# A change to a kernel

A Trainium2 kernel in raw Bass. Each change is traced through the code before it is run; then its result is given, and at the end why.

## The inputs

From the reference program:

~~~python
kernel_name = 'mk_vit_tower_d1_tok_img768_r4_859951'
~~~

The reference program's inputs, by name, type and shape:

~~~text
x: float32 [16, 3, 112, 112]
L0_tok_conv_w: float32 [192, 3, 16, 16]
L0_tok_conv_b: float32 [192]
L0_tok_pos_table: float32 [1024, 192]
L0_attn_W_Q: float32 [12, 192, 64]
L0_attn_b_Q: float32 [12, 64]
L0_attn_W_K: float32 [12, 192, 64]
L0_attn_b_K: float32 [12, 64]
L0_attn_W_V: float32 [12, 192, 64]
L0_attn_b_V: float32 [12, 64]
L0_attn_W_O: float32 [12, 64, 192]
L0_attn_b_O: float32 [192]
L0_ffn_gate_w: float32 [8, 192]
L0_ffn_w13: float32 [8, 1024, 192]
L0_ffn_w2: float32 [8, 192, 512]
L0_ffn_norm_w: float32 [8, 192]
~~~

## The kernel

This version passes the check below. Parts that the changes do not touch are left out, as marked.

~~~python
from contextlib import ExitStack
import numpy as np
import concourse.bass as bass
from concourse import mybir
IMAGES, CHANNELS, SIDE, PATCH = 16, 3, 112, 16
PER_SIDE = SIDE // PATCH
TOK = PER_SIDE * PER_SIDE
D = 192
DA, DR = 128, 64
HEADS, DH = 12, 64
QKV = HEADS * DH
HP = HEADS // 2
EXPERTS, TOPK, HID = 8, 2, 512
N = IMAGES * TOK
CAP = -(-5 * TOPK * N // (4 * EXPERTS))
GRID = 32
PT = 2 * TOK
PAIRS = IMAGES // 2
PH = 4
SLOT = 64
EVEN = TOK + 1
KC = CHANNELS * PATCH * PATCH // 128
STRIDE = 256
EROWS = (CAP + 1) // 2
EC = 2 * EROWS
JT = HID // 128
# ... lines 27 to 32 stand in the diff
FAR = float(1 << 20)
LN_EPS, RMS_EPS = 1e-5, 1e-6
RMS_GAIN, RMS_BIAS = 1.0 + RMS_EPS / 4, LN_EPS * RMS_EPS / 4
IGNORE = -100000.0
def vit_block(nc, patches, conv_w, w_qkv, w_o, w13, w2, by_column, by_row, before, masking, blank, zeros, numbers, places, out):
    f32, f32r, bf16, u32 = mybir.dt.float32, mybir.dt.float32r, mybir.dt.bfloat16, mybir.dt.uint32
    ALU, ACT, AX = mybir.AluOpType, mybir.ActivationFunctionType, mybir.AxisListType
    slots = nc.dram_tensor("slots", [EXPERTS * STRIDE, XW], f32, kind="Internal").ap()
    parts = nc.dram_tensor("parts", [TOPK * N + EXPERTS * STRIDE, D], f32, kind="Internal").ap()
    with ExitStack() as ctx:
        def sb(name, shape, dt=f32):
            return ctx.enter_context(nc.sbuf_tensor(name, shape, dt))
        def sem(name):
            return ctx.enter_context(nc.semaphore(name))
# ... lines 47 to 51 left out
        ident = columns[:, 0:128]
        bq, bk, bv = (columns[:, 128 + w * HP:128 + (w + 1) * HP] for w in range(3))
        gatew = columns[0:D // 2, 128 + 3 * HP:128 + 3 * HP + 2 * EXPERTS].rearrange("q (c e) -> q c e", c=2)
        gains = columns[:, 128 + 3 * HP + 2 * EXPERTS:128 + 3 * HP + 4 * EXPERTS].rearrange("q (e c) -> q e c", c=2)
# ... lines 56 to 58 left out
        tno = rowwise[:, 3 * D + TOPK * EXPERTS:].rearrange("q (p k c) -> q p k c", k=TOPK, c=2)
        earlier = sb("earlier", [PT, PT], bf16)
# ... lines 61 to 73 left out
        kT = sb("kT", [128, HP, PH, 2, TOK])
# ... lines 75 to 79 left out
        sm = sb("sm", [128, 2, HEADS, TOK])
# ... lines 81 to 87 left out
        h2 = sb("h2", [PT, PH, D])
        h2T = sb("h2T", [D // 2, 2, PT])
        stats2 = sb("stats2", [PT, 2, 6])
        mv2 = sb("mv2", [PT, 2, 2])
        ve2 = sb("ve2", [PT, 2, 2])
# ... lines 93 to 99 stand in the diff
        both = sb("both", [PT, PAIRS, EXPERTS], bf16)
        seen = sb("seen", [PT, EXPERTS], bf16)
        gap = sb("gap", [PT, 2])
        ratio = sb("ratio", [PT, 2])
        picked = sb("picked", [PT, 2, TOPK, EXPERTS])
        place = sb("place", [PT, 2, TOPK])
        far = sb("far", [PT, 2, TOPK])
        first = sb("first", [PT, 2, TOPK])
        slotf = sb("slotf", [PT, 2, TOPK])
        slot = sb("slot", [PT, PH, TOPK], u32)
        wsum = sb("wsum", [PT, 2])
        share = sb("share", [PT, 2, TOPK])
        csum = sb("csum", [PT, 2])
        slotw = sb("slotw", [PT, 2, TOPK])
# ... lines 114 to 123 stand in the diff
        raw13 = [raw[:, j * 2 * W13:(j + 1) * 2 * W13] for j in range(2)]
        wsp = wqkv[:].rearrange("q w s c n -> q (w s c n)")[:, 0:8 * W13].rearrange("q (j s c n) -> q j s c n", j=2, s=2, c=2)
        cwe = sb("cwe", [EROWS, EXPERTS, 2])
        toke = sb("toke", [EROWS, EXPERTS, 2], u32)
        zeA = sb("zeA", [128, 2, 2, EC], f32r)
        zeR = sb("zeR", [128, 2, EC], f32r)
        tokens_row = sb("tokens_row", [EROWS, N])
        member = sb("member", [EROWS, len(ONCHIP), N], f32r)
        yo = sb("yo", [EROWS, len(ONCHIP), 2, D], f32r)
        xflat = xp[:].rearrange("p a c t -> p (a c t)")
        w2s = xflat[:, 0:2 * JT * D].rearrange("p (j t d) -> p j t d", j=2, t=JT)
        xe = xflat[:, 2 * JT * D:2 * JT * D + 4 * XW].rearrange("p (j r d) -> p j r d", j=2, r=2)
        vflat = v[:].rearrange("p a n -> p (a n)")
        hT = vflat[:, 0:2 * JT * EC].rearrange("p (j t n) -> p j t n", j=2, t=JT)
# ... lines 138 to 144 stand in the diff
        ld_x = [sem(f"ld_x{p}") for p in range(PH)]
        ld_qkv = [sem(f"ld_qkv{w}") for w in range(3)]
        ld_w = [sem(f"ld_w{j}") for j in range(2)]
        ld_d = [sem(f"ld_d{j}") for j in range(2)]
        ld_e = [sem(f"ld_e{j}") for j in range(2)]
        y_zeroed, all_zeroed, filler_ready = (sem(x) for x in ("y_zeroed", "all_zeroed", "filler_ready"))
        conv_done, yt_done, v_done, qk_done = (sem(x) for x in ("conv_done", "yt_done", "v_done", "qk_done"))
        s_done, pt_done, z_done, wo_done = (sem(x) for x in ("s_done", "pt_done", "z_done", "wo_done"))
        h2t_done, lg_done, before_done = (sem(x) for x in ("h2t_done", "lg_done", "before_done"))
        h_ready, mv_ready, rstd_ready, y_ready, hb_ready = (sem(x) for x in ("h_ready", "mv_ready", "rstd_ready", "y_ready", "hb_ready"))
        yhi_ready, ylo_ready, v_ready, q_ready = (sem(x) for x in ("yhi_ready", "ylo_ready", "v_ready", "q_ready"))
        k_ready, whi_ready, wlo_first, wlo_ready = (sem(x) for x in ("k_ready", "whi_ready", "wlo_first", "wlo_ready"))
        sm_ready, exp_ready, p_ready = (sem(x) for x in ("sm_ready", "exp_ready", "p_ready"))
        pt_ready, z_ready = (sem(x) for x in ("pt_ready", "z_ready"))
        h2_ready, mv2_ready, scale2_ready, index_ready = (sem(x) for x in ("h2_ready", "mv2_ready", "scale2_ready", "index_ready"))
        h2T_ready, row_ready, bscale_ready = (sem(x) for x in ("h2T_ready", "row_ready", "bscale_ready"))
        bvx_ready, bo_done, bo_ready = (sem(x) for x in ("bvx_ready", "bo_done", "bo_ready"))
        both_ready, gap_ready, ratio_ready = (sem(x) for x in ("both_ready", "gap_ready", "ratio_ready"))
        before_read, slot_ready, seen_ready, base_ready = (sem(x) for x in ("before_read", "slot_ready", "seen_ready", "base_ready"))
# ... lines 164 to 174 stand in the diff
        CA = KC // 2
        SOON = 2
        FIRST, LAST = range(PH), range(PH, PAIRS)
        EARLY = PH + 2
# ... lines 179 to 183 left out
        STEPS = range(-2, PAIRS + 2)
        def in_pairs(p):
            return 0 <= p < PAIRS
        def gate_bank(p):
# ... lines 188 to 193 stand in the diff
            return (s + PH + 1,) if -1 <= s < 3 else ()
        def quarter(t, b):
            n = PAIRS // QUARTERS
            return t[b * n * PT:(b + 1) * n * PT, :].rearrange("(p q) d -> q p d", q=PT)
# ... lines 198 to 200 left out
        def all_sent(engine):
            for j in range(2):
                for r in range(2):
                    engine.wait_ge(sent[j][r], 16 * (EXPERTS // 2 - 1))
# ... lines 205 to 211 stand in the diff
                sp.dma_start(raw13[j], w13[e]).then_inc(ld_w[j], 16)
            def load_w2(e, j):
                sp.dma_start(w2s[:, j], w2[e]).then_inc(ld_d[j], 16)
            def load_slots(e, j):
                sp.dma_start(xe[:, j], slots[bass.ds(e * STRIDE, STRIDE), :].rearrange("(p two) d -> p two d", two=2)).then_inc(ld_e[j], 16)
            sp.dma_start(convw[:, 0:CA], conv_w[:, 0:CA]).then_inc(ld_conv[0], 16)
            sp.dma_start(xp[:, 0], patches[0]).then_inc(ld_x[0], 16)
            sp.dma_start(convw[:, CA:KC], conv_w[:, CA:KC]).then_inc(ld_conv[1], 16)
            for p in FIRST[1:]:
                sp.dma_start(xp[:, p], patches[p]).then_inc(ld_x[p], 16)
            for p in FIRST:
                if p < 3:
                    sp.dma_start(raw[:, p * 2 * QKV:(p + 1) * 2 * QKV], w_qkv[p]).then_inc(ld_qkv[p], 16)
                sp.wait_ge(conv_done, p + 1)
                sp.dma_start(xp[:, p], patches[PH + p]).then_inc(ld_x[p], 16)
            sp.dma_start(wo[:], w_o).then_inc(ld_wo, 16)
            for e in range(EXPERTS):
                sp.dma_start(slots[e * STRIDE:(e + 1) * STRIDE, :], blank[e * STRIDE:(e + 1) * STRIDE, :]).then_inc(zeroed, 16)
            sp.dma_start(parts[0:TOPK * N, :].rearrange("(q n) d -> q (n d)", q=LAID), zeros).then_inc(zeroed, 16)
            sp.wait_ge(wlo_ready, 3)
            for j in range(2):
                load_w13(j, j)
            sp.wait_ge(conv_done, PAIRS)
            for j in range(2):
                load_w2(j, j)
            sp.dma_start(tokens_row[:], numbers).then_inc(ld_numbers, 16)
            sp.dma_start(places_row[:].rearrange("q e n -> q (e n)"), places).then_inc(ld_places, 16)
            sp.wait_ge(elo_ready, 1)
# ... lines 240 to 246 stand in the diff
                for k in range(TOPK):
                    sp.wait_ge(scattered[a][k], 16 * PAIRS // 2)
            for e in range(NEAR):
                sp.wait_ge(et_done, e + 1)
                load_slots(e + 2, e)
                if e == 0:
                    for near in range(NEAR):
                        sp.dma_start(late[:, near], slots[bass.ds(near * STRIDE, EC), D:XW].rearrange("(p two) d -> p two d", two=2)).then_inc(ld_late, 16)
            sp.wait_ge(elo_ready, 2)
            load_w13(3, 1)
            for e in range(EXPERTS - 2):
                j = e % 2
                if e >= NEAR:
                    sp.wait_ge(elo_ready, e + 1)
# ... lines 261 to 278 left out
        def _(pe):
            mm = nc.tensor.matmul
            def conv(p, chunks=range(KC)):
# ... lines 282 to 287 left out
                for c in chunks:
                    if p == 0 and c % CA == 0:
                        pe.wait_ge(ld_conv[c // CA], 16)
                    last = mm(ps[0:PT, conv_bank(p), 0:D], xp[:, p % PH, c, :], convw[:, c, :], start=(c == 0), stop=(c == KC - 1))
                if KC - 1 in chunks:
                    last.then_inc(conv_done, 1)
            def transpose_y(p):
                bank = yt_bank(p)
# ... lines 296 to 305 left out
            def values(p):
# ... lines 307 to 311 left out
                for j in range(2):
# ... lines 313 to 318 left out
                    last = mm(o, yR[:, q, :], wqkv[:, 2, 1, 1, c], start=False, stop=True)
# ... lines 320 to 346 left out
            def scores(p):
# ... lines 348 to 355 left out
                for hp in range(HP):
                    if p % PH == 0:
                        pe.wait_ge(k_ready, HP * (p // PH) + max(hp + 1, 4))
                    for i in range(2):
                        c = (hp % 3) * PT + i * TOK
                        for a in range(2):
                            r = slice(DH * a, DH * (a + 1))
                            last = mm(ps[r, hp // 3, c:c + TOK], qT[r, hp, p % PH, i, :], kT[r, hp, p % PH, i, :], start=False, stop=(hp % 3 == 2 and i == 1))
                last.then_inc(s_done, 1)
            def transpose_p(p):
                pe.wait_ge(p_ready, p + 1)
                pe.wait_ge(v_ready, p + 1)
                for hp in range(HP):
                    last = nc.tensor.transpose(ps[:, 2 + hp // 3, (hp % 3) * 128:(hp % 3 + 1) * 128],
                                               prob[:, p % 2, 2 * hp:2 * hp + 2].rearrange("p a t -> p (a t)"), ident[:])
                last.then_inc(pt_done, 1)
            def outputs(p):
# ... lines 373 to 375 left out
                for hp in range(HP):
                    for i in range(2):
                        r = slice(SLOT * i, SLOT * (i + 1))
                        for a in range(2):
                            hd = 2 * hp + a
                            last = mm(ps[DH * a:DH * (a + 1), 4 + i, hp * TOK:(hp + 1) * TOK], v[r, p % PH, DH * hd:DH * (hd + 1)], probT[r, hp, a, :],
                                      start=True, stop=True)
                last.then_inc(z_done, 1)
            def project(p, some=range(HP)):
# ... lines 385 to 389 left out
                for c in some:
                    last = mm(ps[0:PT, wo_bank(p), 0:D], zs[:, p % 2, c, :], wo[:, c, :], start=(c == 0), stop=(c == HP - 1))
                if HP - 1 in some:
                    last.then_inc(wo_done, 1)
            def transpose_h2(p):
                pe.wait_ge(h2_ready, p + 1)
                for c in range(2):
                    last = nc.tensor.transpose(ps[0:D // 2, 6, 256 + c * PT:256 + (c + 1) * PT], h2[:, p % PH, c * D // 2:(c + 1) * D // 2], ident[0:PT, 0:PT])
                last.then_inc(h2t_done, 1)
            def logits(p):
# ... lines 400 to 404 left out
                for c in range(2):
                    last = mm(ps[0:PT, gate_bank(p), 256:256 + EXPERTS], h2T[:, c, :], gatec[:, c, :], start=(c == 0), stop=(c == 1))
# ... lines 407 to 416 left out
            def bias_values():
# ... lines 418 to 422 left out
                for c in range(2):
                    last = mm(ps[0:D // 2, 7, 256:256 + EXPERTS], mean[:], gatew[:, c, :], start=(c == 0), stop=(c == 1))
                last.then_inc(bo_done, 1)
            def keep_busy(n, bank):
                for _ in range(n):
                    mm(ps[:, bank, :], filler[:, 0:128], filler[:], start=True, stop=True)
# ... lines 429 to 455 left out
            for s in STEPS:
# ... lines 457 to 485 left out
                if s == PAIRS:
                    keep_busy(2, 3)
                    logits(PAIRS - 1)
                if in_pairs(s - 2):
                    count_before(s - 2)
# ... lines 491 to 497 stand in the diff
            def transpose_x(e, j):
                for r in range(2):
                    c = r * EROWS
                    nc.tensor.transpose(ps[:, j, c:c + EROWS], xe[0:EROWS, j, r, 0:DA], ident[0:EROWS, 0:EROWS])
                    last = nc.tensor.transpose(ps[0:DR, j, EC + c:EC + c + EROWS], xe[0:EROWS, j, r, DA:D], ident[0:EROWS, 0:EROWS])
# ... lines 503 to 529 stand in the diff
                        pe.wait_ge(ye_ready, 2 * (e - 1) + r + 1)
                    for jt in range(JT):
# ... lines 532 to 565 stand in the diff
                if i == 0:
                    pe.wait_ge(zelo_ready, EXPERTS)
                    pe.wait_ge(hT_ready, JT * (EXPERTS - 1) + 2)
                for p in range(PAIRS):
                    o = ps[0:PT, p // 2, (p % 2) * D:(p % 2 + 1) * D]
                    mm(o, member[:, i, p * PT:(p + 1) * PT], yo[:, i, 0, :], start=(i == 0 and p % 2 == 0), stop=False)
                    last = mm(o, member[:, i, p * PT:(p + 1) * PT], yo[:, i, 1, :], start=False, stop=(i == len(ONCHIP) - 1 and p % 2 == 1))
                    if i == len(ONCHIP) - 1 and p % 2:
                        last.then_inc(combined, 1)
# ... lines 575 to 584 stand in the diff
            down(EXPERTS - 1)
            for i in range(1, len(ONCHIP)):
                combine(i)
        @block.scalar
        def _(act):
            A = nc.scalar.activation
# ... lines 591 to 594 left out
            def y_hi(p):
                act.wait_ge(yt_done, p + 1)
                q, bank = p % PH, yt_bank(p)
                A(yA[:, 0, q, :].rearrange("q (i s) -> q i s", i=2)[:, :, 0:TOK], ps[:, bank, 0:PT].rearrange("q (i t) -> q i t", i=2), ACT.Copy)
                A(yR[0:DR, q, :].rearrange("q (i s) -> q i s", i=2)[:, :, 0:TOK], ps[0:DR, bank, 128:128 + PT].rearrange("q (i t) -> q i t", i=2),
                  ACT.Copy).then_inc(yhi_ready, 1)
            def queries_keys(half, some):
                for n in some:
# ... lines 603 to 605 left out
                    if not w:
                        A(qT[:, hp].rearrange("q a i s -> q (a i) s")[:, :, 0:TOK], o[:, :, 0:TOK], ACT.Identity,
                          bias=bq[:, hp:hp + 1]).then_inc(q_ready, 1)
# ... lines 609 to 617 left out
            def weigh_second(p):
                act.wait_ge(gap_ready, p + 1)
                if p >= 2:
                    act.wait_ge(slot_ready, p - 1)
                act.wait_ge(scale2_ready, p + 1)
                A(ratio[:, p % 2:p % 2 + 1], gap[:, p % 2:p % 2 + 1], ACT.Exp, scale=scale2[:, p % PH, 0:1]).then_inc(ratio_ready, 1)
            def exponentials(p):
# ... lines 625 to 627 left out
                A(prob[:, p % 2, :, 0:TOK], sm[:, p % 2], ACT.Exp, scale=DH ** -0.5).then_inc(exp_ready, 1)
            def values(p):
                act.wait_ge(v_done, p + 1)
                A(v[:, p % PH, :].rearrange("r (j n) -> r j n", j=2), ps[:, 2:4, 0:384], ACT.Copy).then_inc(v_ready, 1)
            def outputs(p):
                act.wait_ge(z_done, p + 1)
                if p >= 2:
                    act.wait_ge(wo_done, p - 1)
                A(zs[:, p % 2].rearrange("q h (i t) -> q i h t", i=2), ps[:, 4:6, 0:HP * TOK].rearrange("q i (h t) -> q i h t", t=TOK), ACT.Copy).then_inc(z_ready, 1)
            def rows(p):
# ... lines 638 to 652 stand in the diff
                    act.wait_ge(lg_done, p)
                A(h2T[:], ps[0:D // 2, 6, 256:256 + 2 * PT].rearrange("q (c t) -> q c t", c=2), ACT.Copy).then_inc(h2T_ready, 1)
            def bases_of(p):
                act.wait_ge(bscale_ready, p + 1)
                A(base[:, p, :], h2[:, p % PH, :], ACT.Identity, scale=bscale[:, p % PH, 0:1], bias=bscale[:, p % PH, 1:2]).then_inc(base_ready, 1)
            def split_hi(e, c):
# ... lines 659 to 661 left out
                A(wsp[:, j, 0, c, :], raw13[j][:, c * W13:(c + 1) * W13], ACT.Copy).then_inc(ehi_ready, 1)
# ... lines 663 to 674 left out
            for s in range(-2, PAIRS):
# ... lines 676 to 679 left out
                if in_pairs(s - 2):
                    rows(s - 2)
# ... lines 682 to 685 left out
                if s == PH - 2:
                    y_hi(PAIRS - 1)
                if s == PAIRS - 1:
# ... lines 689 to 694 stand in the diff
                    weigh_second(s - 2)
                if in_pairs(s - 3):
                    bases_of(s - 3)
                if PH - 1 <= s < PAIRS - 2:
                    split_hi((s - PH + 1) // 2, (s - PH + 1) % 2)
                if s == PAIRS - 1:
                    split_hi(1, 1)
                if s == PH - 2:
# ... lines 703 to 721 stand in the diff
                if e >= 1:
                    act.wait_ge(hT_ready, JT * (e - 1) + jt + 1)
                A(sg[:, jt, :], ps[:, 2 + jt, 0:EC], ACT.Silu).then_inc(sg_ready, 1)
            def weigh(e):
                j = e % 2
                act.wait_ge(toke_ready, e + 1)
                for r in range(2):
                    act.wait_ge(down_done, 2 * e + r + 1)
                    if (e, r) in ONCHIP:
                        A(yo[:, ONCHIP.index((e, r)), 0, :], ps[0:EROWS, 6 + r, 0:D], ACT.Copy, scale=cwe[:, e, r:r + 1]).then_inc(yohi_ready, 1)
                        continue
# ... lines 733 to 739 stand in the diff
            for e in range(EXPERTS - 2):
                for jt in range(JT):
                    silu(e + 1, jt)
                    if jt < 2:
# ... lines 744 to 750 stand in the diff
            for jt in range(JT):
                silu(EXPERTS - 1, jt)
            weigh(EXPERTS - 1)
        @block.gpsimd
        def _(pool):
            P = nc.gpsimd
            P.memset(filler[:], 0.0).then_inc(filler_ready, 1)
            P.memset(mhalf[:], -0.5)
            P.memset(yA[:].bitcast(f32), 0.0)
            P.memset(yR[:].bitcast(f32), 0.0).then_inc(y_zeroed, 1)
            P.memset(qT[:], 0.0)
            P.memset(prob[:], 0.0)
            P.memset(row[:], 0.0)
# ... lines 764 to 790 left out
            def scales2_last():
# ... lines 792 to 796 left out
                P.tensor_scalar(shift2[:, q, 0], mv2[:, :, 0], -1.0, 0.0, ALU.mult, ALU.add).then_inc(pool_seq, 1)
                pool.wait_ge(pool_seq, n + 3)
                P.tensor_tensor(scale2[:, q, :], ve2[:], mhalf[:, None, :].to_broadcast([PT, 2, 2]), ALU.pow).then_inc(pool_seq, 1)
                n += 4
                pool.wait_ge(pool_seq, n)
                P.tensor_tensor(shift2[:, q, 1], shift2[:, q, 0], scale2[:, q, 1], ALU.mult).then_inc(scale2_ready, 2)
            def biased(p):
                pool.wait_ge(y_ready, p + 1)
                pool.wait_ge(bo_ready, 1)
                P.tensor_tensor(h[:, p, :], h[:, p, :], bo[:], ALU.add).then_inc(hb_ready, 1)
            def scatter(p):
                pool.wait_ge(row_ready, p + 1)
                pool.wait_ge(slot_ready, p + 1)
# ... lines 810 to 816 stand in the diff
            for s in range(-1, PAIRS):
                for p in embedded(s - 1):
                    norm(p)
                if in_pairs(s):
                    biased(s)
                if in_pairs(s - 3):
                    scatter(s - 3)
                if in_pairs(s - 1) and s < PAIRS - 1:
                    scales2(s - 1)
# ... lines 826 to 835 stand in the diff
                for r in range(2):
                    if (e, r) in ONCHIP:
                        continue
                    pool.wait_ge(toke_ready, e + 1)
                    pool.wait_ge(ye_ready, 2 * e + r + 1)
                    P.indirect_dma_start(parts, bass.IndirectOffsetOnAxis(toke[:, e, r:r + 1], 0), ye[0:EROWS, e % 2, r, :], None,
                                         bounds_check=TOPK * N + EXPERTS * STRIDE - 1, oob_is_err=True).then_inc(sent[e % 2][r], 16)
        @block.vector
        def _(dve):
            V = nc.vector
            n = 0
            def mark(ins):
                nonlocal n
                n += 1
                ins.then_inc(dve_seq, 1)
                return n
            def then(ins):
                dve.wait_ge(dve_seq, mark(ins))
# ... lines 854 to 864 left out
            def y_lo(p):
                dve.wait_ge(yhi_ready, p + 1)
                q, bank = p % PH, yt_bank(p)
# ... lines 868 to 945 left out
            def share_out(r, halves):
                a = r % 2
                dve.wait_ge(dve_seq, halves)
                return mark(V.tensor_scalar(share[:, a, 1:2], ratio[:, a:a + 1], share[:, a, 0:1], None, ALU.mult))
            def file_rows(r, slotted):
                a = r % 2
                if r >= 2:
                    for k in range(TOPK):
                        dve.wait_ge(scattered[a][k], 16 * (r // 2))
                dve.wait_ge(dve_seq, slotted)
                return mark(V.tensor_tensor(slot[:, r % PH, :], slotf[:, a, :], far[:, a, :], ALU.add))
            def weigh_rows(r, shared):
                a = r % 2
                dve.wait_ge(dve_seq, shared)
                V.scalar_tensor_tensor(row[:, a, :, D], place[:, a, :], float(CAP), share[:, a, :], ALU.is_lt, ALU.mult).then_inc(slot_ready, 1)
            def base_scales(r):
# ... lines 962 to 968 stand in the diff
            def place_rows(r):
                pick(r)
                total = weighed(r)
                placed = count_up(r)
                halves = halve(r, total)
                slotted = settle(r, placed)
                shared = share_out(r, halves)
                filed = file_rows(r, slotted)
                weigh_rows(r, shared)
# ... lines 978 to 987 stand in the diff
                V.tensor_scalar(far[:], place[:], float(CAP), FAR, ALU.is_ge, ALU.mult)
                then(V.tensor_tensor(slotf[:], first[:], place[:], ALU.add))
                then(V.tensor_tensor(slotw[:], slotf[:], far[:], ALU.add))
                low = mark(V.tensor_scalar(above[:], slotw[:], float(STRIDE), FAR, ALU.is_lt, ALU.mult))
# ... lines 992 to 1020 stand in the diff
                last = V.tensor_tensor(wsp[:, j, 1, half, :], raw13[j][:, half * W13:(half + 1) * W13], wsp[:, j, 0, half, :].bitcast(f32), ALU.subtract)
                if half:
                    last.then_inc(elo_ready, 1)
            def split_qkv(w, c, some=slice(0, QKV)):
                dve.wait_ge(whi_ready, w + 1)
                last = V.tensor_tensor(wqkv[:, w, 1, c, some], raw[:, (2 * w + c) * QKV:(2 * w + c + 1) * QKV][:, some],
                                       wqkv[:, w, 0, c, some].bitcast(f32), ALU.subtract)
                if c:
                    last.then_inc(wlo_ready if some.stop == QKV else wlo_first, 1)
            dve.wait_ge(ld_rowwise, 16)
            then(V.tensor_tensor(posb[:], posb[:], convb[:], ALU.add))
# ... lines 1032 to 1055 left out
            for s in range(-2, PAIRS + 1):
# ... lines 1057 to 1082 left out
                    split_lo(0, s - PH)
                if s == PH + 2:
                    dve.wait_ge(v_done, PAIRS)
                    split_lo(1, 0)
# ... lines 1087 to 1103 stand in the diff
                dve.wait_ge(sg_ready, JT * e + jt + 1)
                V.tensor_tensor(hT[:, e % 2, jt, :], sg[:, jt, :], ps[:, 2 + jt, EC:2 * EC], ALU.mult).then_inc(hT_ready, 1)
            def late_rows(e):
                dve.wait_ge(ld_late, 16 * NEAR)
                V.tensor_copy(cwe[:, e, :], late[:, e, :, 0])
                V.tensor_copy(toke[:, e, :], late[:, e, :, 1]).then_inc(toke_ready, 1)
            def members(i):
                e, r = ONCHIP[i]
                V.tensor_scalar(member[:, i, :], tokens_row[:], xe[0:EROWS, e % 2, r, D + 2:D + 3], None, ALU.is_equal).then_inc(member_ready, 1)
            def weigh_lo(i):
                e, r = ONCHIP[i]
                dve.wait_ge(yohi_ready, i + 1)
                V.scalar_tensor_tensor(yo[:, i, 1, :], ps[0:EROWS, 6 + r, 0:D], cwe[:, e, r:r + 1], yo[:, i, 0, :].bitcast(f32),
                                       ALU.mult, ALU.subtract).then_inc(yolo_ready, 1)
            for e in range(NEAR):
                x_lo(e)
                if e == 0:
# ... lines 1121 to 1127 stand in the diff
                    gated(e + 1, jt)
                    if jt < 2:
                        split_lo(e + 2, jt)
                if e == 0:
                    for near in range(NEAR):
                        late_rows(near)
                x_lo(e + 2)
            dve.wait_ge(ld_numbers, 16)
# ... lines 1136 to 1138 left out
                weigh_lo(i)
            for jt in range(JT):
                gated(EXPERTS - 1, jt)
            n4 = PAIRS // PARTS
# ... lines 1143 to 1149 stand in the diff
            add_part(1, 0)
            weigh_lo(3)
            back = add_part(0, 1)
            dve.wait_ge(dve_seq, back)
            added = add_part(1, 1)
            dve.wait_ge(dve_seq, added)
            for b in range(QUARTERS):
                dve.wait_ge(combined, b + 1)
                V.tensor_tensor(quarter_of(base, b), quarter_of(base, b), ps[0:PT, b, 0:2 * D].rearrange("q (p d) -> q p d", p=2), ALU.add).then_inc(out_ready, 1)
def kernel(x, L0_tok_conv_w, L0_tok_conv_b, L0_tok_pos_table, L0_attn_W_Q, L0_attn_b_Q, L0_attn_W_K, L0_attn_b_K,
# ... lines 1160 to 1162 left out
    A = np.asarray
# ... lines 1164 to 1168 left out
    def rows(a):
        return np.broadcast_to(A(a).reshape(1, -1), (PT, A(a).size))
# ... lines 1171 to 1181 left out
    row_of = np.arange(TOPK * N, dtype=np.float32).reshape(TOPK, PT, PAIRS).transpose(1, 2, 0)
# ... lines 1183 to 1215 left out
~~~

## The check

Each version is built for the chip and then run in the instruction-level simulator with its race detector on. The run must end, and the outputs must be finite and agree with the reference within bounds. A version can fail by a data race, a semaphore race, a deadlock, NaN or inf, wrong values, a read of memory that it has not written, or a refusal by the build. The simulator fills memory that was never written with NaN and refuses most reads of bytes that still belong to an earlier tile.

## Change 1, to the kernel above

~~~diff
--- before.py
+++ after.py
@@ -27,6 +27,7 @@
 XW = D + 4
 LAID = 112
 NEAR = 2
+SINCE = PAIRS - 3
 ONCHIP = ((EXPERTS - 2, 0), (EXPERTS - 2, 1), (EXPERTS - 1, 0), (EXPERTS - 1, 1))
 PARTS = 2
 QUARTERS = 4
@@ -93,7 +94,7 @@
         scale2 = sb("scale2", [PT, PH, 2])
         shift2 = sb("shift2", [PT, PH, 2])
         bscale = sb("bscale", [PT, PH, 2])
-        row = sb("row", [PT, 2, TOPK, XW])
+        row = sb("row", [PT, 3, TOPK, XW])
         top = sb("top", [PT, 2, 8])
         topi = sb("topi", [PT, 2, 8], u32)
         oneh = sb("oneh", [PT, 2, TOPK, EXPERTS])
@@ -114,10 +115,13 @@
         above = sb("above", [PT, 2, TOPK])
         nearat = sb("nearat", [PT, 2, NEAR])
         places_row = sb("places_row", [PT, NEAR, EC])
-        onehot = sb("onehot", [PT, 2, NEAR, EC], f32r)
-        nearhi = sb("nearhi", [PT, 2, D], f32r)
-        nearlo = sb("nearlo", [PT, 2, D], f32r)
-        zlast = sm[0:PT].rearrange("q a h t -> q (a h t)")[:, 0:2 * D].rearrange("q (a d) -> q a d", a=2)
+        slotw_of = sb("slotw_of", [PT, TOPK])
+        above_of = sb("above_of", [PT, TOPK])
+        nearat_of = sb("nearat_of", [PT, NEAR])
+        onehot = sb("onehot", [PT, PAIRS - SINCE, NEAR, EC], f32r)
+        nearhi = sb("nearhi", [PT, PAIRS - SINCE, D], f32r)
+        nearlo = sb("nearlo", [PT, PAIRS - SINCE, D], f32r)
+        zlast = sm[0:PT].rearrange("q a h t -> q (a h t)")[:, 0:(PAIRS - SINCE) * D].rearrange("q (a d) -> q a d", d=D)
         late = sb("late", [EROWS, NEAR, 2, XW - D])
         base = sb("base", [PT, PAIRS, D])
         W13 = 2 * HID
@@ -138,7 +142,8 @@
         sg = vflat[:, 2 * JT * EC:2 * JT * EC + 4 * EC].rearrange("p (k n) -> p k n", k=4)
         qflat = qT[:].rearrange("p a b c d -> p (a b c d)")
         ye = qflat[:, 0:4 * D].rearrange("p (j r d) -> p j r d", j=2, r=2)
-        part = sb("part", [PT, TOPK, PAIRS, D])
+        kflat = kT[:].rearrange("p a b c d -> p (a b c d)")
+        part = [f[0:PT, n:n + PAIRS * D].rearrange("q (p d) -> q p d", p=PAIRS) for f, n in ((kflat, 0), (qflat, 4 * D))]
         ps = ctx.enter_context(nc.psum_tensor("ps", [128, 8, 512], f32))
         ld_columns, ld_rowwise, ld_before, ld_masks, ld_wo, zeroed = (sem(x) for x in ("ld_columns", "ld_rowwise", "ld_before", "ld_masks", "ld_wo", "zeroed"))
         ld_conv = [sem(f"ld_conv{j}") for j in range(2)]
@@ -164,11 +169,11 @@
         scattered = [[sem(f"scattered{a}{k}") for k in range(TOPK)] for a in range(2)]
         dve_seq, pool_seq = sem("dve_seq"), sem("pool_seq")
         et_done, gu_done, down_done = sem("et_done"), sem("gu_done"), sem("down_done")
-        zehi_ready, zelo_ready, sg_ready, hT_ready = (sem(x) for x in ("zehi_ready", "zelo_ready", "sg_ready", "hT_ready"))
+        zahi_ready, zalo_ready, zehi_ready, zelo_ready, sg_ready, hT_ready = (sem(x) for x in ("zahi_ready", "zalo_ready", "zehi_ready", "zelo_ready", "sg_ready", "hT_ready"))
         ehi_ready, elo_ready, toke_ready, ye_ready = (sem(x) for x in ("ehi_ready", "elo_ready", "toke_ready", "ye_ready"))
         sent = [[sem(f"sent{j}{r}") for r in range(2)] for j in range(2)]
-        ld_numbers, ld_places, ld_late, onehot_ready, nearhi_ready, zlast_ready, nearlo_ready = (
-            sem(x) for x in ("ld_numbers", "ld_places", "ld_late", "onehot_ready", "nearhi_ready", "zlast_ready", "nearlo_ready"))
+        ld_numbers, ld_places, ld_late, onehot_ready, nearhi_ready, zlast_ready, nearlo_first, nearlo_ready = (
+            sem(x) for x in ("ld_numbers", "ld_places", "ld_late", "onehot_ready", "nearhi_ready", "zlast_ready", "nearlo_first", "nearlo_ready"))
         ld_part = [[sem(f"ld_part{k}{b}") for b in range(PARTS)] for k in range(TOPK)]
         member_ready, yohi_ready, yolo_ready, combined = (sem(x) for x in ("member_ready", "yohi_ready", "yolo_ready", "combined"))
         out_ready, stored = sem("out_ready"), sem("stored")
@@ -188,6 +193,8 @@
             return 7 if p < PAIRS - 1 else 6
         def wo_bank(p):
             return 6 if p < PAIRS - 1 else 2
+        def row_of(p):
+            return p % 2 if p < PAIRS - 1 else 2
         def embedded(s):
             return (s + EARLY + 2,) if -2 <= s < 0 else ()
         def normed(s):
@@ -205,7 +212,7 @@
         def load_part(engine, k, b):
             n = PAIRS // PARTS
             rows_ = parts[k * N:(k + 1) * N, :].rearrange("(q p) d -> q p d", p=PAIRS)
-            engine.dma_start(part[:, k, b * n:(b + 1) * n, :], rows_[:, b * n:(b + 1) * n, :]).then_inc(ld_part[k][b], 16)
+            engine.dma_start(part[k][:, b * n:(b + 1) * n, :], rows_[:, b * n:(b + 1) * n, :]).then_inc(ld_part[k][b], 16)
         @block.sync
         def _(sp):
             def load_w13(e, j):
@@ -240,7 +247,7 @@
             load_w13(2, 0)
             for a in range(2):
                 for k in range(TOPK):
-                    sp.wait_ge(scattered[a][k], 16 * (PAIRS - 2) // 2)
+                    sp.wait_ge(scattered[a][k], 16 * ((SINCE + 1 - a) // 2))
             for e in range(NEAR):
                 load_slots(e, e)
             for a in range(2):
@@ -491,7 +498,7 @@
                 for p in embedded(s):
                     conv(p)
                 if s >= PAIRS:
-                    keep_busy((3, 9)[s - PAIRS], 3)
+                    keep_busy((3, 0)[s - PAIRS], 3)
                 if s == PH - 2:
                     queries_keys(1)
                     scores(s + 2)
@@ -503,27 +510,41 @@
                 last.then_inc(et_done, 1)
             def gate_up(e):
                 j = e % 2
-                pe.wait_ge(zehi_ready, e + 1)
+                soon = 2 if e == 0 else 1
+                def bank(jt, u):
+                    return ps[:, 2 + jt, u * EC:(u + 1) * EC], slice(u * HID + 128 * jt, u * HID + 128 * (jt + 1))
+                def rounded(jt, u):
+                    o, w = bank(jt, u)
+                    mm(o, wsp[:, j, 0, 0, w], zeA[:, j, 0, :], start=(u == 0), stop=False)
+                    mm(o, wsp[:, j, 1, 0, w], zeA[:, j, 0, :], start=False, stop=False)
+                pe.wait_ge(zahi_ready, e + 1)
                 pe.wait_ge(elo_ready, e + 1)
-                for jt in range(JT):
+                for jt in range(soon):
                     if e >= 1:
                         pe.wait_ge(hT_ready, JT * (e - 1) + jt + 1)
                     for u in range(2):
-                        o = ps[:, 2 + jt, u * EC:(u + 1) * EC]
-                        w = slice(u * HID + 128 * jt, u * HID + 128 * (jt + 1))
-                        mm(o, wsp[:, j, 0, 0, w], zeA[:, j, 0, :], start=True, stop=False)
-                        mm(o, wsp[:, j, 1, 0, w], zeA[:, j, 0, :], start=False, stop=False)
+                        rounded(jt, u)
+                for jt in range(JT):
+                    if jt >= soon and e >= 1:
+                        pe.wait_ge(hT_ready, JT * (e - 1) + jt + 1)
+                    for u in range(2):
+                        o, w = bank(jt, u)
+                        if jt >= soon:
+                            rounded(jt, u)
+                        if jt == 0 and u == 0:
+                            pe.wait_ge(zalo_ready, e + 1)
+                        mm(o, wsp[:, j, 0, 0, w], zeA[:, j, 1, :], start=False, stop=False)
                         if jt == 0 and u == 0:
                             pe.wait_ge(zelo_ready, e + 1)
-                        mm(o, wsp[:, j, 0, 0, w], zeA[:, j, 1, :], start=False, stop=False)
                         mm(o, wsp[:, j, 0, 1, w], zeR[:, j, :], start=False, stop=False)
-                        last = mm(o, wsp[:, j, 1, 1, w], zeR[:, j, :], start=False, stop=True)
+                        last = mm(o, wsp[:, j, 1, 1, w], zeR[:, j, :], start=False, stop=(u == 1))
                     last.then_inc(gu_done, 1)
-            def down(e):
+            def down(e, halves=range(2)):
                 j = e % 2
-                pe.wait_ge(hT_ready, JT * (e + 1))
-                pe.wait_ge(ld_d[j], 16 * (e // 2 + 1))
-                for r in range(2):
+                if 0 in halves:
+                    pe.wait_ge(hT_ready, JT * (e + 1))
+                    pe.wait_ge(ld_d[j], 16 * (e // 2 + 1))
+                for r in halves:
                     if (e - 1, r) in ONCHIP:
                         pe.wait_ge(yolo_ready, ONCHIP.index((e - 1, r)) + 1)
                     elif e >= 1:
@@ -532,34 +553,37 @@
                         last = mm(ps[0:EROWS, 6 + r, 0:D], hT[:, j, jt, r * EROWS:(r + 1) * EROWS], w2s[:, j, jt, :],
                                   start=(jt == 0), stop=(jt == JT - 1))
                     last.then_inc(down_done, 1)
-            def spread(part, p, e, begin=False, end=False):
-                q, c = ps[:, e, 0:EC], ps[0:DR, e, EC:2 * EC]
-                if begin:
-                    mm(q, part[:, p % 2, 0:DA], onehot[:, p % 2, e, :], start=True, stop=False)
-                mm(c, part[:, p % 2, DA:D], onehot[:, p % 2, e, :], start=False, stop=False)
-                if not begin:
-                    last = mm(q, part[:, p % 2, 0:DA], onehot[:, p % 2, e, :], start=False, stop=end)
+            def spread(part, p, e, end=False):
+                n = p - SINCE
+                mm(ps[0:DR, e, EC:2 * EC], part[:, n, DA:D], onehot[:, n, e, :], start=False, stop=False)
+                last = mm(ps[:, e, 0:EC], part[:, n, 0:DA], onehot[:, n, e, :], start=False, stop=end)
                 if end:
                     last.then_inc(et_done, 1)
             def stored_rows(e):
                 pe.wait_ge(ld_e[e], 16)
                 for r in range(2):
                     c = r * EROWS
-                    mm(ps[0:DR, e, EC + c:EC + c + EROWS], xe[0:EROWS, e, r, DA:D], ident[0:EROWS, 0:EROWS], start=False, stop=False)
-                    mm(ps[:, e, c:c + EROWS], xe[0:EROWS, e, r, 0:DA], ident[0:EROWS, 0:EROWS], start=False, stop=False)
-            def remainder_rows(e):
-                for p in (PAIRS - 2, PAIRS - 1):
-                    spread(nearlo, p, e, end=(p == PAIRS - 1))
+                    mm(ps[:, e, c:c + EROWS], xe[0:EROWS, e, r, 0:DA], ident[0:EROWS, 0:EROWS], start=(r == 0), stop=False, is_transpose=True)
+                    mm(ps[0:DR, e, EC + c:EC + c + EROWS], xe[0:EROWS, e, r, DA:D], ident[0:EROWS, 0:EROWS], start=False, stop=False, is_transpose=True)
+            def rounded_rows(p):
+                pe.wait_ge(nearhi_ready, p - SINCE + 1)
+                for e in range(NEAR):
+                    pe.wait_ge(onehot_ready, NEAR * (p - SINCE) + e + 1)
+                    spread(nearhi, p, e)
             pe.wait_ge(sm_ready, PAIRS)
-            for p in (PAIRS - 2, PAIRS - 1):
-                pe.wait_ge(nearhi_ready, p - PAIRS + 3)
-                for e in range(NEAR):
-                    pe.wait_ge(onehot_ready, NEAR * (p - PAIRS + 2) + e + 1)
-                    spread(nearhi, p, e, begin=(p == PAIRS - 2))
             for e in range(NEAR):
                 stored_rows(e)
-                pe.wait_ge(nearlo_ready, 1)
-                remainder_rows(e)
+            rounded_rows(SINCE)
+            pe.wait_ge(nearlo_first, 1)
+            for e in range(NEAR):
+                spread(nearlo, SINCE, e)
+            keep_busy(3, 3)
+            for p in (PAIRS - 2, PAIRS - 1):
+                rounded_rows(p)
+            for p in (PAIRS - 2, PAIRS - 1):
+                pe.wait_ge(nearlo_ready, p - PAIRS + 3)
+                for e in range(NEAR):
+                    spread(nearlo, p, e, end=(p == PAIRS - 1))
             def combine(i):
                 pe.wait_ge(member_ready, i + 1)
                 pe.wait_ge(yolo_ready, i + 1)
@@ -575,10 +599,12 @@
             gate_up(0)
             for e in range(EXPERTS - 2):
                 gate_up(e + 1)
+                if e == 0:
+                    down(e, (0,))
                 pe.wait_ge(ld_e[e % 2], 16 * (e // 2 + 2))
                 pe.wait_ge(zelo_ready, e + 1)
                 transpose_x(e + 2, e % 2)
-                down(e)
+                down(e, (1,) if e == 0 else range(2))
             down(EXPERTS - 2)
             gate_up(EXPERTS - 1)
             combine(0)
@@ -638,15 +664,15 @@
                 act.wait_ge(scale2_ready, p + 1)
                 if p == 0:
                     act.wait_ge(ld_rowwise, 16)
-                if p >= 2:
+                if 2 <= p < PAIRS - 1:
                     for k in range(TOPK):
                         act.wait_ge(scattered[p % 2][k], 16 * (p // 2))
-                A(row[:, p % 2, :, 0:D], h2[:, p % PH, None, :].to_broadcast([PT, TOPK, D]), ACT.Identity, scale=scale2[:, p % PH, 1:2],
+                A(row[:, row_of(p), :, 0:D], h2[:, p % PH, None, :].to_broadcast([PT, TOPK, D]), ACT.Identity, scale=scale2[:, p % PH, 1:2],
                   bias=shift2[:, p % PH, 1:2])
-                A(row[:, p % 2, :, D + 1:D + 3], tno[:, p], ACT.Copy).then_inc(row_ready, 1)
+                A(row[:, row_of(p), :, D + 1:D + 3], tno[:, p], ACT.Copy).then_inc(row_ready, 1)
             def near_rows(copy, p):
                 act.wait_ge(scale2_ready, p + 1)
-                return A(copy[:, p % 2, :], h2[:, p % PH, :], ACT.Identity, scale=scale2[:, p % PH, 1:2], bias=shift2[:, p % PH, 1:2])
+                return A(copy[:, p - SINCE, :], h2[:, p % PH, :], ACT.Identity, scale=scale2[:, p % PH, 1:2], bias=shift2[:, p % PH, 1:2])
             def transposed_h2(p):
                 act.wait_ge(h2t_done, p + 1)
                 if p >= 1:
@@ -689,6 +715,9 @@
                     weigh_second(s - 2)
                 if in_pairs(s):
                     outputs(s)
+                if s == PAIRS - 1:
+                    near_rows(nearhi, SINCE).then_inc(nearhi_ready, 1)
+                    near_rows(zlast, SINCE).then_inc(zlast_ready, 1)
                 if in_pairs(s - 1):
                     transposed_h2(s - 1)
                 if in_pairs(s - 2) and s < PAIRS - 1:
@@ -703,19 +732,16 @@
                     queries_keys(1, range(HP))
                     exponentials(s + 2)
             transposed_h2(PAIRS - 1)
-            bases_of(PAIRS - 3)
-            for p in (PAIRS - 2, PAIRS - 1):
-                weigh_second(p)
             for p in (PAIRS - 2, PAIRS - 1):
                 near_rows(nearhi, p).then_inc(nearhi_ready, 1)
             for p in (PAIRS - 2, PAIRS - 1):
                 near_rows(zlast, p).then_inc(zlast_ready, 1)
             for p in (PAIRS - 2, PAIRS - 1):
-                rows(p)
+                weigh_second(p)
             def x_hi(e):
                 j = e % 2
                 act.wait_ge(et_done, e + 1)
-                A(zeA[:, j, 0, :], ps[:, j, 0:EC], ACT.Copy, scale=gains[:, e, 0:1])
+                A(zeA[:, j, 0, :], ps[:, j, 0:EC], ACT.Copy, scale=gains[:, e, 0:1]).then_inc(zahi_ready, 1)
                 A(zeR[0:DR, j, :], ps[0:DR, j, EC:2 * EC], ACT.Copy, scale=gains[0:DR, e, 1:2]).then_inc(zehi_ready, 1)
             def silu(e, jt):
                 act.wait_ge(gu_done, JT * e + jt + 1)
@@ -733,7 +759,8 @@
                     if e >= 2:
                         act.wait_ge(sent[j][r], 16 * (e // 2))
                     A(ye[0:EROWS, j, r, :], ps[0:EROWS, 6 + r, 0:D], ACT.Copy, scale=cwe[:, e, r:r + 1]).then_inc(ye_ready, 1)
-            for e in range(2):
+            for e in range(NEAR):
+                rows(PAIRS - 2 + e)
                 x_hi(e)
             for jt in range(JT):
                 silu(0, jt)
@@ -744,7 +771,7 @@
                         split_hi(e + 2, jt)
                 x_hi(e + 2)
                 if e == 0:
-                    for p in (PAIRS - 2, PAIRS - 1):
+                    for p in range(SINCE, PAIRS):
                         bases_of(p)
                 weigh(e)
             weigh(EXPERTS - 2)
@@ -810,7 +837,7 @@
                 if p == 0:
                     pool.wait_ge(zeroed, 16 * (EXPERTS + 1))
                 for k in range(TOPK):
-                    P.indirect_dma_start(slots, bass.IndirectOffsetOnAxis(slot[:, p % PH, k:k + 1], 0), row[:, p % 2, k, :], None,
+                    P.indirect_dma_start(slots, bass.IndirectOffsetOnAxis(slot[:, p % PH, k:k + 1], 0), row[:, row_of(p), k, :], None,
                                          bounds_check=EXPERTS * STRIDE - 1, oob_is_err=False).then_inc(scattered[p % 2][k], 16)
             for p in range(EARLY):
                 norm(p)
@@ -826,10 +853,13 @@
                 if in_pairs(s - 2) and s < PAIRS - 1:
                     pool.wait_ge(before_done, s - 1)
                     P.tensor_tensor(seen[:], seen[:], both[:, s - 2, :], ALU.add).then_inc(seen_ready, 1)
-            scatter(PAIRS - 3)
+            pool.wait_ge(nearhi_ready, 1)
+            pool.wait_ge(zlast_ready, 1)
+            P.tensor_tensor(nearlo[:, 0, :], zlast[:, 0, :], nearhi[:, 0, :].bitcast(f32), ALU.subtract).then_inc(nearlo_first, 1)
             scales2_last()
             for e in range(NEAR):
                 pool.wait_ge(ld_e[e], 16)
+            scatter(PAIRS - 3)
             scatter(PAIRS - 2)
             scatter(PAIRS - 1)
             for e in range(EXPERTS):
@@ -962,7 +992,7 @@
                 a, q = r % 2, r % PH
                 dve.wait_ge(slot_ready, r + 1)
                 kept = csum[:, a:a + 1]
-                then(V.reduce_sum(kept, row[:, a, :, D], AX.X))
+                then(V.reduce_sum(kept, row[:, row_of(r), :, D], AX.X))
                 dve.wait_ge(scale2_ready, r + 1)
                 V.tensor_scalar(bscale[:, q, 0:1], kept, scale2[:, q, 0:1], 1.0, ALU.mult, ALU.add)
                 V.scalar_tensor_tensor(bscale[:, q, 1:2], kept, scale2[:, q, 0:1], shift2[:, q, 0:1], ALU.mult, ALU.mult).then_inc(bscale_ready, 1)
@@ -978,10 +1008,23 @@
                 dve.wait_ge(dve_seq, filed)
                 if r < PAIRS - 3:
                     base_scales(r)
-            def place_last():
+            def near_slots():
+                a = SINCE % 2
+                then(V.tensor_tensor(slotw_of[:], slotf[:, a, :], far[:, a, :], ALU.add))
+                V.tensor_scalar(above_of[:], slotw_of[:], float(STRIDE), FAR, ALU.is_lt, ALU.mult)
+                then(V.tensor_tensor(nearat_of[:, 0:1], slotw_of[:, 0:1], slotw_of[:, 1:2], ALU.min))
+                then(V.tensor_tensor(above_of[:], above_of[:], slotw_of[:], ALU.add))
+                return mark(V.tensor_tensor(nearat_of[:, 1:2], above_of[:, 0:1], above_of[:, 1:2], ALU.min))
+            def mark_place(p, e, at):
+                V.tensor_scalar(onehot[:, p - SINCE, e, :], places_row[:, e, :], at, None, ALU.is_equal).then_inc(onehot_ready, 1)
+            def place_last(nearest_of):
                 u, w = PAIRS - 2, PAIRS - 1
                 q = slice(u % PH, u % PH + 2)
                 pick(u)
+                dve.wait_ge(ld_places, 16)
+                dve.wait_ge(dve_seq, nearest_of)
+                for e in range(NEAR):
+                    mark_place(SINCE, e, nearat_of[:, e:e + 1])
                 pick(w)
                 dve.wait_ge(before_read, PAIRS)
                 then(V.reduce_sum(place[:], picked[:], AX.X))
@@ -992,29 +1035,28 @@
                 nearest = mark(V.tensor_tensor(nearat[:, :, 0], slotw[:, :, 0], slotw[:, :, 1], ALU.min))
                 dve.wait_ge(dve_seq, low)
                 raised = mark(V.tensor_tensor(above[:], above[:], slotw[:], ALU.add))
-                dve.wait_ge(ld_places, 16)
                 dve.wait_ge(dve_seq, nearest)
-                def mark_place(r, e):
-                    V.tensor_scalar(onehot[:, r % 2, e, :], places_row[:, e, :], nearat[:, r % 2, e:e + 1], None, ALU.is_equal).then_inc(onehot_ready, 1)
                 dve.wait_ge(dve_seq, raised)
                 second = mark(V.tensor_tensor(nearat[:, :, 1], above[:, :, 0], above[:, :, 1], ALU.min))
-                mark_place(u, 0)
+                mark_place(u, 0, nearat[:, 0, 0:1])
                 dve.wait_ge(dve_seq, second)
-                mark_place(u, 1)
-                mark_place(w, 0)
-                mark_place(w, 1)
+                mark_place(u, 1, nearat[:, 0, 1:2])
+                for e in range(NEAR):
+                    mark_place(w, e, nearat[:, 1, e:e + 1])
+                for p in (u, w):
+                    dve.wait_ge(nearhi_ready, p - SINCE + 1)
+                    dve.wait_ge(zlast_ready, p - SINCE + 1)
+                    V.tensor_tensor(nearlo[:, p - SINCE, :], zlast[:, p - SINCE, :], nearhi[:, p - SINCE, :].bitcast(f32), ALU.subtract).then_inc(nearlo_ready, 1)
                 dve.wait_ge(ratio_ready, PAIRS)
                 total = mark(V.tensor_scalar(wsum[:], ratio[:], 1.0, None, ALU.add))
                 for a in range(2):
                     for k in range(TOPK):
-                        dve.wait_ge(scattered[a][k], 16 * (u // 2))
+                        dve.wait_ge(scattered[a][k], 16 * ((SINCE + 1 - a) // 2))
                 V.tensor_tensor(slot[:, q, :], slotf[:], far[:], ALU.add)
                 dve.wait_ge(dve_seq, total)
                 then(V.reciprocal(share[:, :, 0], wsum[:]))
                 then(V.tensor_tensor(share[:, :, 1], ratio[:], share[:, :, 0], ALU.mult))
-                V.scalar_tensor_tensor(row[:, :, :, D], place[:], float(CAP), share[:], ALU.is_lt, ALU.mult).then_inc(slot_ready, 2)
-                dve.wait_ge(zlast_ready, 2)
-                V.tensor_tensor(nearlo[:], zlast, nearhi[:].bitcast(f32), ALU.subtract).then_inc(nearlo_ready, 1)
+                V.scalar_tensor_tensor(row[:, row_of(u):row_of(w) + 1:row_of(w) - row_of(u), :, D], place[:], float(CAP), share[:], ALU.is_lt, ALU.mult).then_inc(slot_ready, 2)
             def split_lo(e, half):
                 j = e % 2
                 dve.wait_ge(ehi_ready, 2 * e + half + 1)
@@ -1087,17 +1129,18 @@
                 if s == PH - 2:
                     keys(1, range(HP))
                     soften(s + 2)
-            base_scales(PAIRS - 3)
+            nearest_of = near_slots()
             residual_and_choose(PAIRS, PAIRS - 1)
-            place_last()
+            place_last(nearest_of)
             def x_lo(e):
                 j = e % 2
                 if e >= NEAR:
                     dve.wait_ge(ld_e[j], 16 * (e // 2 + 1))
                     V.tensor_copy(cwe[:, e, :], xe[0:EROWS, j, :, D])
                     V.tensor_copy(toke[:, e, :], xe[0:EROWS, j, :, D + 1]).then_inc(toke_ready, 1)
+                dve.wait_ge(zahi_ready, e + 1)
+                V.scalar_tensor_tensor(zeA[:, j, 1, :], ps[:, j, 0:EC], gains[:, e, 0:1], zeA[:, j, 0, :].bitcast(f32), ALU.mult, ALU.subtract).then_inc(zalo_ready, 1)
                 dve.wait_ge(zehi_ready, e + 1)
-                V.scalar_tensor_tensor(zeA[:, j, 1, :], ps[:, j, 0:EC], gains[:, e, 0:1], zeA[:, j, 0, :].bitcast(f32), ALU.mult, ALU.subtract)
                 V.scalar_tensor_tensor(zeR[DR:128, j, :], ps[0:DR, j, EC:2 * EC], gains[0:DR, e, 1:2], zeR[0:DR, j, :].bitcast(f32),
                                        ALU.mult, ALU.subtract).then_inc(zelo_ready, 1)
             def gated(e, jt):
@@ -1121,7 +1164,7 @@
                     split_lo(1, 1)
             for jt in range(JT):
                 gated(0, jt)
-            for r in (PAIRS - 2, PAIRS - 1):
+            for r in range(SINCE, PAIRS):
                 base_scales(r)
             for e in range(EXPERTS - 2):
                 for jt in range(JT):
@@ -1143,7 +1186,7 @@
             def add_part(k, b):
                 some = slice(n4 * b, n4 * (b + 1))
                 dve.wait_ge(ld_part[k][b], 16)
-                return mark(V.tensor_tensor(base[:, some, :], base[:, some, :], part[:, k, some, :], ALU.add))
+                return mark(V.tensor_tensor(base[:, some, :], base[:, some, :], part[k][:, some, :], ALU.add))
             front = add_part(0, 0)
             dve.wait_ge(dve_seq, front)
             weigh_lo(2)
~~~

### Trace

1. Hunks in the diff's order.
- `SINCE` = PAIRS-3 = 5.
- `row` goes to 3 slots. `onehot`, `nearhi`, `nearlo` and `zlast` go to 3 pairs. `slotw_of`, `above_of` and `nearat_of` are new.
- `part` becomes views on `kT` and `qT`.
- Semaphores `zahi_ready`, `zalo_ready` and `nearlo_first` are new, and so is `row_of`.
- SP: the `scattered` thresholds before the first `load_slots`.
- PE: `keep_busy`, `gate_up`, `down`, `spread`, `stored_rows`, and banks 0 to 7 in the tail.
- ACT: `rows`, `near_rows`, `x_hi`, `bases_of` and `weigh_second` order.
- Pool: first `nearlo`, and `scatter(5)` delayed.
- DVE: `near_slots`, `place_last`, `base_scales(5)` and `x_lo`.

2. Shapes. TOK=49, PT=98, PAIRS=8, CAP=245, EROWS=123, EC=246. `sm` holds 2*12*49 = 1176 floats per partition, and `zlast` takes 3*192 = 576. `part[0]` takes 0:1536 of `kT` (6*4*2*49 = 2352). `part[1]` takes 768:2304 of `qT`, beside `ye` at 0:768. `qT`'s declaration is left out, but even with 49 in the last dimension it holds 2352. Removing the old `part` frees 12288 bytes, while `row` adds 1568, `onehot` 1968, and the two near buffers 1536. Space shrinks.

3. Can the part loads overwrite live `kT` or `qT`? Their last shown readers are the scores of pair 7. The parts carry rows of the experts' scatter, sent after `ye_ready`, long after those scores. The load call sites are left out. `ye` already occupies `qT` in the same period, and nothing printed reads `kT` that late.

4. Row slots. `row_of(5)`=1, `row_of(6)`=0, `row_of(7)`=2. The slice in `place_last` is 0:3:2, indices 0 and 2, matching `share`'s a=0 and a=1. `rows(6)` waits `scattered[0][k]` at 48, that is pairs 0, 2 and 4. `rows(7)` writes a slot with no earlier scatter, after `P.memset(row[:], 0.0)`. Closed.

5. Scatter thresholds. (SINCE+1-a)//2 gives 3 for a=0 and 2 for a=1, so 48 and 32: pairs 0 to 4. Could `scatter(5)` fill the 32 on `scattered[1]` early? Pool issues it only after `pool.wait_ge(ld_e[e], 16)`, and SP starts those loads only after both thresholds. Pairs 1 and 3 have landed by then. The DVE wait on the same values guards slots 2 and 3 of `slot` and row 0, whose old readers are scatters 2, 3 and 4. Closed. The later SP wait of 64 needs all of 5, 6, 7, which follow the loads.

6. Does `zlast` for pair 5 overwrite live `sm`? ACT writes floats 0:192, in the half of even pairs, at s=7 after `outputs(7)`. That waited `z_done` 8, hence PE's `p_ready` 8, hence the exponentials of pairs 6 and 7. `soften` for 6 is older still. Closed.

7. Pool order. `nearlo[:, 0, :]` waits `nearhi_ready` 1 and `zlast_ready` 1 from ACT at s=7. Those need `scale2_ready` 6, from Pool's `scales2(5)` at s=6. `scales2_last` follows, and ACT's near rows 6 and 7 then need 7 and 8. No cycle. The operands are all SBUF and the subtract is elementwise. Whether the builder objects to Pool writing f32r is something the Trainium skill does not say; no printed line forbids it.

8. DVE. `near_slots` reads `slotf` and `far` at a=1, left by `place_rows(5)`. `above_of` is written one instruction before a `then`, and the queue is strict FIFO, so the next reader follows a later completion. `nearat_of` is waited by `nearest_of`. `onehot_ready` runs 1,2 for pair 5, 3,4 for 6, 5,6 for 7, matching `NEAR * (p - SINCE) + e + 1`. `nearlo_ready` 1 and 2 match PE's `p - PAIRS + 3`. DVE waits `nearhi_ready` and `zlast_ready` 2 and 3, which ACT issues before `weigh_second(6)`, so the later `ratio_ready` wait cannot deadlock.

9. `base_scales(5)` moves after `gated(0, ...)`; it reads row 1, column D, which `scatter(5)` only reads. `bscale_ready` stays in order 6, 7, 8. `bases_of(5)` reads h2 slot 1, last rewritten for pair 5. Closed.

10. Banks 0 and 1. `stored_rows(e)` starts with r=0, `start=True` on 128 partitions, clearing the whole bank's bits. The other three transposes find clear bits and overwrite disjoint columns (0, 123, 246, 369). Does a later `spread` with `start=False` add onto them? The Trainium skill's PSUM page says that an fp32 transpose did set the bits, unlike a bf16 one. `xe`, `ident` and `ps` are f32, so it adds. `ld_e` and `sm_ready` PAIRS precede. The bank of `count_before` is left out; the wait on `onehot_ready` no longer precedes the first write here, so this cannot be settled.

11. `gate_up`. For each bank 2+jt, u=0 has `start=True` and u=1 `start=False`. The clear covers the bank, so u=1 (columns 246:492) overwrites first. At e=0 banks 2 and 3 get their rounded products, then the remainders; no second start reaches them. At e>=1 `hT_ready` 4(e-1)+jt+1 guards each bank. `zeA[:, j, 1]` is read after `zalo_ready`, `zeR` after `zelo_ready`, which itself follows `zehi_ready`. Closed.

12. `down(0, (0,))` needs `hT_ready` 4, from gated(0), which needs `gu_done` 4. `down(0, (1,))` uses bank 7. `down_done` order is kept.

13. `x_hi` and `x_lo`. ACT's first read of bank j raises `zahi_ready`, and DVE then reads `ps[:, j, 0:EC]` while ACT reads `ps[0:DR, j, EC:2 * EC]`. Bank and quadrants 0 and 1 are shared. The PSUM page says that even read against read collides on silicon. No memory is written by either, so no value depends on the order; PE rewrites bank j only after `zelo_ready`. Whether the simulator's detector counts two reads as a bank conflict is not shown. It is the riskiest place.

14. ACT tail. `rows(6)`, `x_hi(0)`, `rows(7)`, `x_hi(1)`. `x_hi(0)` needs `et_done` 1, which needs `nearlo_ready` 2, independent of the rows. `scatter(7)` needs `row_ready` 8, reached afterwards. SP's wait for 64 clears. Closed.

15. Weighing. Every count, alias and accumulation group printed closes. The riskiest new access is the DVE read of bank j beside ACT's; PE's next write is held by `pe.wait_ge(zelo_ready, e + 1)`, and two reads do not alter data. If the detector does flag it, the failure is a bank conflict. The forecast is a pass, with that reservation.

Verdict before the run: it passes the check (chance of passing: 66 in 100).

### Result

The version failed with a data race.

~~~text
PsumBankConflict: PSUM bank conflict (core 0): DVE READ(ps) and the earlier Activation READ(ps) both use PSUM bank 0, partitions 0-31, and nothing orders them: the earlier instruction is Activation instruction #115 and engine DVE is only synchronized with Activation instructions through #114.
Prior Instruction I-2084 : ACT Activation out=[dt.float32r@zeR_set:[[492, 64], [1, 246]]] in=[dt.float32@ps_set+246:[[4096, 64], [1, 246]], 0, dt.float32@columns_set+163:[[178, 64], [1, 1]], 0] func=ActivationFunctionType.Copy  update:S[zehi_ready]++1
Current Instruction I-3129 : DVE TensorScalarPtr wait:S[zahi_ready]>=1 out=[dt.float32r@zeA_set+246:[[984, 128], [1, 246]]] in=[dt.float32@ps_set:[[4096, 128], [1, 246]], dt.float32@columns_set+162:[[178, 128], [1, 1]], dt.float32@zeA_set:[[984, 128], [1, 246]]] op0=AluOpType.mult reverse0=False op1=AluOpType.subtract reverse1=False apply_transpose=False is_tensor_scalar_addr=False is_scalar_tensor_tensor=True is_tensor_tensor_scan=False negate_second_output=False  update:S[zalo_ready]++1
~~~

## Trying a fix

Step 13 found this pair and wrongly let it through. ACT #115, updating `zehi_ready`, reads bank 0 from column 246; the DVE read behind `zahi_ready` is synchronized only through #114. Both reads must be ordered, so `x_lo` has to wait for `zehi_ready` before its first PSUM read.

~~~diff
--- before.py
+++ after.py
@@ -1139,7 +1139,6 @@
                     V.tensor_copy(cwe[:, e, :], xe[0:EROWS, j, :, D])
                     V.tensor_copy(toke[:, e, :], xe[0:EROWS, j, :, D + 1]).then_inc(toke_ready, 1)
-                dve.wait_ge(zahi_ready, e + 1)
+                dve.wait_ge(zehi_ready, e + 1)
                 V.scalar_tensor_tensor(zeA[:, j, 1, :], ps[:, j, 0:EC], gains[:, e, 0:1], zeA[:, j, 0, :].bitcast(f32), ALU.mult, ALU.subtract).then_inc(zalo_ready, 1)
-                dve.wait_ge(zehi_ready, e + 1)
                 V.scalar_tensor_tensor(zeR[DR:128, j, :], ps[0:DR, j, EC:2 * EC], gains[0:DR, e, 1:2], zeR[0:DR, j, :].bitcast(f32),
                                        ALU.mult, ALU.subtract).then_inc(zelo_ready, 1)
~~~

The `zehi_ready` count covers both ACT reads of bank j, since #114 precedes #115 on one engine, so DVE starts after both. PE keeps its early start on `zahi_ready` and its separate `zalo_ready` wait. ACT raises `zehi_ready` without waiting for DVE in between, so no cycle arises. No space or count changes. A later fault, in the split `down` or the part loads, may still have been hidden. Chance of passing: 80 in 100.

The patched version passed the check.

The run confirms that waiting for `zehi_ready` before both VectorE reads removes the reported conflict, and no second fault showed; the patched version was not run on a chip. The patch cures the fault. It gives up the overlap of the first remainder with ScalarE's second rounding; TensorE's early start on `zahi_ready` and its separate wait on `zalo_ready` stay.

## Why change 1 failed

The deciding rule comes from the Trainium skill's PSUM page, and the message agrees: two engines on one bank and quadrant at once collide, read against read included, at disjoint columns too. Before the change, one wait stood ahead of both VectorE reads. On a chip the overlap raises `PSUM_COLLISION`, and colliding reads mostly return wrong data. The two reads are free to overlap there (not run).

The trace in hindsight. Step 13 went wrong. It closed on "No memory is written by either, so no value depends on the order". The same PSUM page contradicts this: colliding readers mostly get wrong data. The step also left open whether the detector counts two reads; the result shows that it does. The printed `.then_inc(zahi_ready, 1)` before the second activation, beside `dve.wait_ge(zahi_ready, e + 1)` ahead of the VectorE read, already showed the unordered pair.

Step 15 repeated the error with "two reads do not alter data". TensorE's wait, which it names rightly for TensorE's next write, does not order ScalarE against VectorE.

Step 8 holds for the `above_of` read. The `then` on `nearat_of[:, 0:1]` waits for the completion of an instruction issued after the write of `above_of`, so the reader does not rest on issue order alone.

To carry over. When a semaphore is split so that a second engine starts after the first of two PSUM reads, check whether the remaining read shares a bank and a 32-partition quadrant with the second engine's access. Any two accesses by different engines, two reads included, need an order there even at disjoint columns.
